# A change to a kernel

A Trainium2 kernel in raw Bass for eight cores. Each change is traced through the code before it is run; then its result is given, and at the end why.

## The inputs

From the reference program:

~~~python
kernel_name = 'mk_seq_postln_d1_jaxref_1024_c6b7c8'
~~~

The reference program's inputs, by name, type and shape, before any split over the cores:

~~~text
L0_attn_x: float32 [8, 2048, 1024]
L0_attn_Wq: float32 [1024, 1024]
L0_attn_bq: float32 [1024]
L0_attn_Wk: float32 [1024, 1024]
L0_attn_bk: float32 [1024]
L0_attn_Wv: float32 [1024, 1024]
L0_attn_bv: float32 [1024]
L0_attn_Wo: float32 [1024, 1024]
L0_attn_bo: float32 [1024]
L0_attn_Wrf: float32 [1, 16, 64, 64]
L0_ffn_base_W: float32 [1024, 1024]
L0_ffn_base_b: float32 [1024]
L0_ffn_disc_mu: float32 [8, 1024]
L0_ffn_disc_sigma: float32 [8, 1024]
L0_ffn_down_W: float32 [8, 1024, 64]
L0_ffn_down_b: float32 [8, 64]
L0_ffn_up_W: float32 [8, 64, 1024]
L0_ffn_up_b: float32 [8, 1024]
L0_ffn_conv_W: float32 [8, 1024, 1024]
L0_ffn_conv_b: float32 [8, 1024]
~~~

## The kernel

This version passes the check below. Parts that the changes do not touch are left out, as marked.

~~~python
from contextlib import ExitStack
import numpy as np
import concourse.bass as bass
import concourse.mybir as mybir
from concourse.bass_utils import run_bass_kernel_spmd
F32 = mybir.dt.float32
BF16 = mybir.dt.bfloat16
AF = mybir.ActivationFunctionType
ALU = mybir.AluOpType
AX = mybir.AxisListType
NCORES = 8
L = 2048
D = 1024
C = 8
LT = 16
E = 8
EPS_ATTN = 1e-6
EPS_LN = 1e-5
W3_H = 0
W3_MSEL = 2048
W3_WD = 3072
W3_WU = 3584
W3_CB = 4104
W3_BB = 3072
Y_MSTAT = 3072
Y_MCOLS = 3312
Y_LTERM = 3328
Y_DISC = 3456
Y_MTMP = 3648
S_EX = 1
S_T = 2
S_DEN = 3
S_LN = 4
S_WO = 7
S_ADD = 8
S_RS = 9
S_AP = 10
S_X2T = 11
NSTEP = S_X2T + 31
NST = 6
HELD = (6, 7, 8)
LAST = [6, 7, 8, 0, 9, 1, 10, 2, 11, 3, 12, 13, 4, 14, 15, 5]
PART = (3, 7, 11, 14, 15)
BSTEP = [33, 34, 35, 36, 37, 38, 39, 40]
def build_program():
    nc = bass.Bass("TRN2", target_bir_lowering=False)
    def din(name, shape, dt=F32):
        return nc.dram_tensor(name, shape, dt, kind="ExternalInput").ap()
# ... lines 49 to 69 left out
    out = nc.dram_tensor("out", [L, D], F32, kind="ExternalOutput").ap()
    out_t = out.rearrange("(t p) d -> t p d", p=128)
    with ExitStack() as ctx:
        def sb(name, shape, dt=BF16):
            return ctx.enter_context(nc.sbuf_tensor(name, shape, dt))
        def pst(name):
            return ctx.enter_context(nc.psum_tensor(name, [128, 512], F32))
        xt = sb("xt", [128, 16384])
        xr = sb("xr", [128, 16384])
        ekr = sb("ekr", [128, 16384])
        w1 = sb("w1", [128, 8192])
        w2 = sb("w2", [128, 8192])
        w3 = sb("w3", [128, 8192])
        w4 = sb("w4", [128, 8192])
        yt = sb("yt", [128, 8192])
        gt = sb("gt", [128, 8192])
        kring = sb("kring", [128, 3072])
        nring = sb("nring", [128, 1024])
# ... lines 88 to 95 left out
        dcol = sb("dcol", [128, 24], F32)
        dbf = sb("dbf", [128, 16])
        dprow = sb("dprow", [1, 128])
# ... lines 99 to 118 left out
        bias = ekr.bitcast(F32)[:, 4352:5376]
        bqw = gt[:, 4096:6144].rearrange("p (k c m) -> p k c m", k=2, c=C)
        pb = [pst(f"pb{i}") for i in range(8)]
        pbb = [p.bitcast(BF16) for p in pb]
        def sem(name):
            return ctx.enter_context(nc.semaphore(name))
# ... lines 125 to 144 left out
        y_mm = sem("y_mm")
# ... lines 146 to 148 left out
        n_mm = sem("n_mm")
        g_mm = sem("g_mm")
# ... lines 151 to 164 left out
        y_ev = sem("y_ev")
        g_eva = sem("g_eva")
# ... lines 167 to 177 left out
        v_eps = sem("v_eps")
        v_nz = sem("v_nz")
        k2_sq = sem("k2_sq")
        acc_r = sem("acc_r")
# ... lines 182 to 184 left out
        dblk_ev = sem("dblk_ev")
        nt_ev = sem("nt_ev")
        g_evv = sem("g_evv")
        v_disc = sem("v_disc")
        b_col = sem("b_col")
        a_ev = sem("a_ev")
        b_ev = sem("b_ev")
        mx_rd = sem("mx_rd")
        sub_ad = sem("sub_ad")
# ... lines 194 to 210 left out
        nmb = sem("nmb")
        phn = sem("phn")
        g_hone = sem("g_hone")
        def kt(i):
            return kring[:, (i % 3) * 512:(i % 3) * 512 + 512]
        def k2(i):
            return kring[:, 1536 + (i % 3) * 512:2048 + (i % 3) * 512]
        def lnd(i):
            return kring.bitcast(F32)[:, (i % 2) * 512:(i % 2) * 512 + 512]
        def rd(i):
            return kring[:, 2048 + (i % 2) * 512:2560 + (i % 2) * 512]
        def phi(i):
            return ekr[:, (i % 8) * 512:(i % 8) * 512 + 512]
        def eqr(i):
            return ekr[:, 4096 + (i % 3) * 512:4608 + (i % 3) * 512]
        def subr(i):
            return ekr.bitcast(F32)[:, 2816 + (i % 3) * 512:3328 + (i % 3) * 512]
        def mxn(i):
            return mx[:, (i % 3) * 8:(i % 3) * 8 + 8]
        def dblk(c):
            return nring[:, c * 128:c * 128 + 128]
        def w0(c):
            return w0pb[:, c * 128:c * 128 + 128]
        def x2t(lt, kc):
            b = (lt // 4) * 4096 + kc * 512 + (lt % 4) * 128
            return xt[:, b:b + 128]
        G_EVA = [2, 3, 5, 6, 8, 9, 11, 12]
        G_EVV = [0, 1, 1, 2, 2, 3, 3, 4]
        def x2t_wait(e, lt):
            e.wait_ge(d_x2[lt % 2], 16 * (lt // 2 + 1))
            if lt >= 1:
                e.wait_ge(d_x2[(lt - 1) % 2], 16 * ((lt - 1) // 2 + 1))
        def ek4(i):
            ltb, c = divmod(i, 8)
            e = ekr[:, ltb * 4096:ltb * 4096 + 4096].rearrange("p (j f) -> p j f", j=4)
            return e[:, :, c * 128:c * 128 + 128]
        def lns(lt):
            return lnst[:, (lt % 4) * 20:(lt % 4) * 20 + 20]
        blk = ctx.enter_context(nc.Block())
        @blk.tensor
        def _(t):
            for i in range(33):
                if i < 32:
# ... lines 254 to 260 left out
                    for kc in range(C):
                        if i == 0 and kc % 2 == 0:
                            t.wait_ge(d_x0[kc // 2], 16)
                        mm = t.matmul(pb[i % 2][:, 0:512],
                                      w1[:, c * 1024 + kc * 128:c * 1024 + kc * 128 + 128],
                                      xt[:, ltb * 4096 + kc * 512:ltb * 4096 + kc * 512 + 512],
                                      start=(kc == 0), stop=(kc == C - 1))
                    mm.then_inc(k_mm, 1)
                if i >= 1:
                    n = i - 1
# ... lines 271 to 275 left out
                    for j in range(4):
                        o = pb[2 + n % 2][:, j * 128:j * 128 + 128]
                        t.matmul(o, kt(n)[:, j * 128:j * 128 + 128], w0(n % 8), start=True,
                                 stop=False)
                        mm = t.matmul(o, k2(n)[:, j * 128:j * 128 + 128], negmask_s[:],
                                      start=False, stop=True)
                    mm.then_inc(ek_mm, 1)
            t.wait_ge(ek_ex, 32)
            for g in range(16):
                half, kc = divmod(g, 8)
                if g >= 4:
                    t.wait_ge(y_ev, g - 3)
                for lt in range(LT):
                    if g == 0 and lt % 4 == 0:
                        t.wait_ge(d_xr[lt // 4], 16)
                    mm = t.matmul(pb[g % 4][:, 0:512],
                                  xr[:, lt * 1024 + kc * 128:lt * 1024 + kc * 128 + 128],
                                  ekr[:, lt * 1024 + half * 512:lt * 1024 + half * 512 + 512],
                                  start=(lt == 0), stop=(lt == LT - 1))
                mm.then_inc(y_mm, 1)
                if g == 1:
                    t.wait_ge(acc_a, 24)
                    t.wait_ge(d_const, 80)
                    for c in range(C):
                        mm = t.matmul(pb[4][:, c:c + 1], acc[:, c * 128:c * 128 + 128],
                                      onesf_s[:, 0:1], start=True, stop=True)
                    mm.then_inc(dcol_mm, 1)
                if g == 3:
                    t.wait_ge(d_ch, 1)
                    t.matmul(pb[5][:, 0:8], blk1_s[:], dcol[:, 0:8], start=True,
                             stop=True).then_inc(z_mm, 1)
                if g == 5:
                    t.wait_ge(d_ch, 5)
                    t.wait_ge(d_ident, 16)
                    for c in range(C):
                        t.matmul(pb[6 + c // 4][0:1, (c % 4) * 128:(c % 4) * 128 + 128],
                                 dbf[:, c:c + 1], identb_s[:], start=True, stop=True)
                    t.matmul(pb[4][0:1, 128:256], dbf[:, 8:9], identb_s[:], start=True,
                             stop=True).then_inc(drow_mm, 1)
                if g >= 8:
                    for i in (2 * g - 16, 2 * g - 15):
# ... lines 317 to 320 left out
                        if i >= 2:
                            t.wait_ge(a_ev, i - 1)
                        for j in range(4):
                            wb = (qh * 4 + j) * 1024 + qk * 128
                            mm = t.matmul(pb[6 + i % 2][:, j * 128:j * 128 + 128],
                                          w2[:, wb:wb + 128], w0(qh * 4 + j), start=True,
                                          stop=True)
                        mm.then_inc(a_mm, 1)
            t.wait_ge(b_col, 2)
            for c in range(C):
                o = pb[4 + c // 4][:, (c % 4) * 128:(c % 4) * 128 + 128]
                t.matmul(o, bqw[:, 0, c, :], w0(c), start=True, stop=False)
                mm = t.matmul(o, bqw[:, 1, c, :], w0(c), start=False, stop=True)
            mm.then_inc(b_mm, 1)
            t.wait_ge(d_wv, 16)
            t.wait_ge(d_wo, 16)
            t.wait_ge(d_rows, 16)
            t.wait_ge(drow_ev, 1)
            t.wait_ge(y_ev, 16)
            for s in range(C + 2):
                if s < C:
                    nb = pb[(0, 1, 6)[s % 3]]
                    if s == 2:
                        t.wait_ge(a_ev, 15)
                    if s >= 3:
                        t.wait_ge(nt_ev, s - 2)
                    for kc in range(C):
                        b = kc * 1024 + s * 128
                        t.matmul(nb[:, 0:128], w3[:, b:b + 128], yt[:, b:b + 128],
                                 start=(kc == 0), stop=False)
                    t.matmul(nb[:, 0:128], kring[0:1, s * 128:s * 128 + 128],
                             kring[0:1, 2048 + s * 128:2176 + s * 128],
                             start=False, stop=True).then_inc(n_mm, 1)
                if s >= 2:
                    c = s - 2
                    t.wait_ge(nt_ev, c + 1)
                    if c == 1:
                        t.wait_ge(b_ev, 1)
                    if c >= 2:
                        t.wait_ge(g_eva, G_EVA[c - 2])
                        if c % 2 == 1:
                            t.wait_ge(g_evv, G_EVV[c - 2])
                    for half in range(2):
                        o = pb[2 + 2 * (c % 2) + half][:, 0:512]
                        mm = t.matmul(o, nring[:, c * 128:c * 128 + 128],
                                      w4[:, c * 1024 + half * 512:c * 1024 + half * 512 + 512],
                                      start=True, stop=(c > 0))
                        if c == 0:
                            mm = t.matmul(o, dprow[:],
                                          kring[0:1, 1024 + half * 512:1536 + half * 512],
                                          start=False, stop=True)
                        mm.then_inc(g_mm, 1)
            def base(lt, oh, bank, alone):
                for kc in range(C):
                    wb = kc * 1024 + oh * 512
                    mm = t.matmul(bank[:, 0:512], x2t(lt, kc), w2[:, wb:wb + 512],
                                  start=(kc == 0), stop=(alone and kc == C - 1))
                return mm
            def base_aside(lt, oh, bank):
                x2t_wait(t, lt)
                base(lt, oh, bank, True).then_inc(base_mm, 1)
            for g in range(NSTEP):
                n = g
                if n < 32:
                    lt, half = divmod(n, 2)
                    if n == 0:
                        t.wait_ge(a_ev, 16)
                        t.wait_ge(nt_ev, 8)
                    if n >= 2:
                        t.wait_ge(s_ad, n - 1)
                    for kc in range(C):
                        wb = kc * 1024 + half * 512
                        mm = t.matmul(pb[n % 2][:, 0:512], x2t(lt, kc), w1[:, wb:wb + 512],
                                      start=(kc == 0), stop=(kc == C - 1))
                    mm.then_inc(s_mm, 1)
                n = g - S_WO
                if 0 <= n < 32:
                    lt, half = divmod(n, 2)
                    t.wait_ge(phn, 2 * lt + 2)
                    if n == 0:
                        t.wait_ge(g_eva, 12)
                        t.wait_ge(g_evv, 4)
                    if n >= 2:
                        t.wait_ge(res_ad, n - 1)
                    for c in range(C):
                        mm = t.matmul(pb[5 + half][:, 0:512],
                                      phi(2 * lt + c // 4)[:, (c % 4) * 128:(c % 4) * 128 + 128],
                                      gt[:, c * 1024 + half * 512:c * 1024 + half * 512 + 512],
                                      start=(c == 0), stop=(c == C - 1))
                    mm.then_inc(wo_mm, 1)
                if g in BSTEP:
                    i = BSTEP.index(g)
                    if i == 0:
                        t.wait_ge(d_wbase, 16)
                        t.wait_ge(s_ad, 32)
                    if i >= 2:
                        t.wait_ge(st_ad, i - 1)
                    base_aside(i // 2, i % 2, pb[i % 2])
                n = g - S_DEN
                if 0 <= n < 32:
                    if n == 0:
                        t.wait_ge(dblk_ev, 1)
                    t.wait_ge(d_t[n % 3], 16 * (n // 3 + 1))
                    if n >= 1:
                        t.wait_ge(den_ln, n)
                    for j in range(4):
                        mm = t.matmul(pb[4][:, j * 128:j * 128 + 128], dblk((n % 2) * 4 + j),
                                      phi(n)[:, j * 128:j * 128 + 128], start=True, stop=True)
                    mm.then_inc(den_mm, 1)
                if g == NSTEP - 1:
                    base_aside(4, 0, pb[2])
            def held(i, oh):
                base(HELD[i], oh, pb[2 * i + oh], False)
            base_aside(4, 1, pb[3])
            t.wait_ge(den_ln, 32)
            base_aside(5, 0, pb[4])
            t.wait_ge(res_ad, 32)
            base_aside(5, 1, pb[5])
            t.wait_ge(st_ad, 8)
            held(0, 0)
            t.wait_ge(l_ch, 4)
            t.matmul(pb[6][:, 0:8], onesf_s[:], lsum[:, 0:8], start=True,
                     stop=True).then_inc(loss_mm, 1)
            held(0, 1)
            t.wait_ge(st_ad, 10)
# ... lines 446 to 450 left out
            for ltb in range(4):
                if ltb >= 2:
                    t.wait_ge(h_ev, ltb - 1)
                for kc in range(C):
                    mm = t.matmul(pb[6 + ltb % 2][0:64, 0:512],
                                  w3[:, W3_WD + kc * 64:W3_WD + kc * 64 + 64],
                                  xt[:, ltb * 4096 + kc * 512:ltb * 4096 + kc * 512 + 512],
                                  start=(kc == 0), stop=(kc == C - 1))
                mm.then_inc(h_mm, 1)
            t.wait_ge(st_ad, 12)
            held(2, 0)
# ... lines 462 to 464 left out
            for kc in range(C):
                if kc % 2 == 0:
                    t.wait_ge(d_wct[kc // 2], 16)
                for oh in range(2):
                    mm = t.matmul(pb[6 + oh][0:65, 0:512],
                                  w3[:, W3_WU + kc * 65:W3_WU + kc * 65 + 65],
                                  wc[:, kc * 1024 + oh * 512:kc * 1024 + oh * 512 + 512],
                                  start=(kc == 0), stop=(kc == C - 1))
            mm.then_inc(m_mm, 1)
            for i, lt in enumerate(LAST):
                if i >= 4:
                    t.wait_ge(o_ap, i - 3)
                for oh in range(2):
                    bank = pb[2 * (i % 4) + oh]
                    if lt >= NST:
                        if lt not in HELD:
                            base(lt, oh, bank, False)
                        t.matmul(bank[:, 0:512], identb_s[:],
                                 xr[:, lt * 1024 + oh * 512:lt * 1024 + oh * 512 + 512],
                                 start=False, stop=False)
                    if i == 0 and oh == 0:
                        t.wait_ge(m_ev, 1)
                        t.wait_ge(mb_ad, 1)
                        t.wait_ge(g_hone, 1)
                    mm = t.matmul(bank[:, 0:512], w3[0:65, W3_H + lt * 128:W3_H + lt * 128 + 128],
                                  w3[0:65, W3_MSEL + oh * 512:W3_MSEL + oh * 512 + 512],
                                  start=(lt < NST), stop=True)
                mm.then_inc(out_mm, 1)
        @blk.scalar
        def _(a):
            a.preload_act_table_set("natural_log_exp_and_others")
            a.wait_ge(d_const, 80)
            for i in range(33):
                if i < 32:
                    a.wait_ge(k_mm, i + 1)
                    if i >= 3:
                        a.wait_ge(ek_mm, i - 2)
                    a.activation(kt(i), pb[i % 2][:, 0:512], AF.Identity,
                                 bias=smallsb[:, 8 + i % 8:9 + i % 8], scale=1.0).then_inc(k_ev, 1)
                if i >= 1:
                    n = i - 1
                    a.wait_ge(ek_mm, n + 1)
                    a.activation(ek4(n), pb[2 + n % 2][:].rearrange("p (j f) -> p j f", j=4),
                                 AF.Exp, bias=0.0, scale=1.0).then_inc(ek_ex, 1)
            for g in range(16):
                half, kc = divmod(g, 8)
                a.wait_ge(y_mm, g + 1)
                a.activation(yt[:, kc * 1024 + half * 512:kc * 1024 + half * 512 + 512],
                             pb[g % 4][:, 0:512], AF.Identity, bias=0.0,
                             scale=1.0).then_inc(y_ev, 1)
            a.wait_ge(b_mm, 1)
            for half in range(2):
                x = a.activation(bias[:, half * 512:half * 512 + 512], pb[4 + half][:, 0:512],
                                 AF.Identity, bias=0.0, scale=1.0)
            x.then_inc(b_ev, 1)
            for c in range(C):
                for half in range(2 - c % 2):
                    a.wait_ge(g_mm, 2 * c + half + 1)
                    a.activation(gt[:, c * 1024 + half * 512:c * 1024 + half * 512 + 512],
                                 pb[2 + 2 * (c % 2) + half][:, 0:512], AF.Identity, bias=0.0,
                                 scale=1.0).then_inc(g_eva, 1)
            a.wait_ge(v_eps, 1)
            for g in range(NSTEP):
                n = g - S_LN
                if 0 <= n < 32:
                    a.wait_ge(den_mm, n + 1)
                    a.activation(lnd(n), pb[4][:, 0:512], AF.Ln, bias=0.0,
                                 scale=1.0).then_inc(den_ln, 1)
                    a.wait_ge(den_ln, n + 1)
                    if n >= 2:
                        a.wait_ge(phn, n - 1)
                    a.activation(rd(n), lnd(n), AF.Exp, bias=0.0, scale=-1.0).then_inc(rden, 1)
                n = g - S_EX
                if 0 <= n < 32:
                    a.wait_ge(sub_ad, n + 1)
                    if n >= 3:
                        a.wait_ge(d_t[n % 3], 16 * (n // 3))
                    a.activation(eqr(n), subr(n), AF.Exp, bias=0.0, scale=1.0).then_inc(eq_ex, 1)
                lt, odd = divmod(g - S_AP, 2)
                if 0 <= lt < LT and odd == 0:
                    ls = lns(lt)
                    a.wait_ge(nma, lt + 1)
                    a.activation(xr[:, lt * 1024:lt * 1024 + 512], zst[lt % 3][:, 0:512],
                                 AF.Identity, bias=ls[:, 16:17], scale=ls[:, 15:16])
                    a.activation(xr[:, lt * 1024 + 512:lt * 1024 + 1024],
                                 zst[lt % 3][:, 512:1024], AF.Identity, bias=ls[:, 16:17],
                                 scale=ls[:, 15:16]).then_inc(x2_ap, 1)
                lt, odd = divmod(g - S_RS, 2)
                if 0 <= lt < LT and odd == 0:
                    ls = lns(lt)
                    a.wait_ge(aga, lt + 1)
                    a.activation(ls[:, 14:15], ls[:, 13:14], AF.Ln, bias=epscol[:],
                                 scale=1.0).then_inc(lna, 1)
                    a.wait_ge(lna, lt + 1)
                    a.activation(ls[:, 15:16], ls[:, 14:15], AF.Exp, bias=0.0,
                                 scale=-0.5).then_inc(rsa, 1)
            a.wait_ge(v_bd, 3)
            for ltb in range(4):
                a.wait_ge(h_mm, ltb + 1)
                a.activation(w3[0:64, W3_H + ltb * 512:W3_H + ltb * 512 + 512],
                             pb[6 + ltb % 2][0:64, 0:512], AF.Relu, bias=bdcol[:],
                             scale=1.0).then_inc(h_ev, 1)
            a.wait_ge(m_mm, 1)
            a.activation(w3[0:64, W3_MSEL:W3_MSEL + 512], pb[6][0:64, 0:512], AF.Identity,
                         bias=0.0, scale=1.0)
            a.activation(w3[0:64, W3_MSEL + 512:W3_MSEL + 1024], pb[7][0:64, 0:512],
                         AF.Identity, bias=0.0, scale=1.0).then_inc(m_ev, 1)
            for s in range(LT + 1):
                if s >= 1:
# ... lines 574 to 578 left out
                    for oh in range(2):
                        x = a.activation(zst[i % 3][:, oh * 512:oh * 512 + 512],
                                         pb[2 * (i % 4) + oh][:, 0:512], AF.Identity,
                                         bias=ls[:, 16:17], scale=ls[:, 15:16])
                    x.then_inc(o_ap, 1)
                if s < LT:
                    ls = lns(s)
                    a.wait_ge(agb, s + 1)
                    a.activation(ls[:, 14:15], ls[:, 13:14], AF.Ln, bias=epscol[:],
                                 scale=1.0).then_inc(lnb, 1)
                    a.wait_ge(lnb, s + 1)
                    a.activation(ls[:, 15:16], ls[:, 14:15], AF.Exp, bias=0.0,
                                 scale=-0.5).then_inc(rsb, 1)
        @blk.vector
        def _(v):
            v.memset(epscol[:], EPS_LN).then_inc(v_eps, 1)
            v.memset(nring[:], 0.0).then_inc(v_nz, 1)
            v.wait_ge(d_const, 80)
            bq = smallsb[:, 0:8].unsqueeze(2).to_broadcast([128, 8, 128])
# ... lines 598 to 621 left out
            v.wait_ge(dcol_mm, 1)
            v.tensor_copy(dcol[:, 0:8], pb[4][:, 0:8]).then_inc(d_ch, 1)
            v.wait_ge(z_mm, 1)
            v.reciprocal(dcol[:, 8:16], pb[5][:, 0:8]).then_inc(d_ch, 1)
            v.wait_ge(d_ch, 2)
            v.tensor_mul(dcol[:, 16:24], dcol[:, 0:8], dcol[:, 8:16]).then_inc(d_ch, 1)
            v.wait_ge(d_ch, 3)
            v.tensor_scalar(dcol[:, 16:24], dcol[:, 16:24], EPS_ATTN, None,
                            ALU.add).then_inc(d_ch, 1)
            v.wait_ge(d_ch, 4)
            v.tensor_copy(dbf[:, 0:8], dcol[:, 0:8])
            v.tensor_copy(dbf[:, 8:16], dcol[:, 16:24]).then_inc(d_ch, 1)
            v.wait_ge(drow_mm, 1)
            v.tensor_copy(kring[0:1, 2048:2560], pb[6][0:1, 0:512])
            v.tensor_copy(kring[0:1, 2560:3072], pb[7][0:1, 0:512])
            v.tensor_scalar(dprow[:], pb[4][0:1, 128:256], 0.5, None,
                            ALU.mult).then_inc(drow_ev, 1)
            for i in range(16):
                v.wait_ge(a_mm, i + 1)
                v.tensor_copy(w1[:, i * 512:i * 512 + 512], pb[6 + i % 2][:, 0:512]).then_inc(a_ev, 1)
            for s in range(C + 2):
                if s < C:
                    c = s
                    nb = pb[(0, 1, 6)[s % 3]]
                    if c == 0:
                        v.wait_ge(v_nz, 1)
                    v.wait_ge(n_mm, c + 1)
                    v.tensor_scalar(nring[0:64, c * 128:c * 128 + 64], nb[0:64, 0:64],
                                    dcol[0:64, 8 + c:9 + c], None, ALU.mult)
                    v.tensor_scalar(nring[64:128, c * 128 + 64:c * 128 + 128],
                                    nb[64:128, 64:128], dcol[64:128, 8 + c:9 + c], None,
                                    ALU.mult).then_inc(nt_ev, 1)
                if s >= 2 and s % 2 == 1:
                    c = s - 2
                    v.wait_ge(g_mm, 2 * c + 2)
                    v.tensor_copy(gt[:, c * 1024 + 512:c * 1024 + 1024],
                                  pb[5][:, 0:512]).then_inc(g_evv, 1)
            v.wait_ge(g_mm, 16)
            for c in range(C):
                x = v.tensor_scalar(dblk(c), blk1_s[:], dcol[:, 16 + c:17 + c], None, ALU.mult)
            x.then_inc(dblk_ev, 1)
            def loss_weights():
                v.wait_ge(d_const, 80)
                mu3 = smallsb[:, 16:80].rearrange("p (c e) -> p c e", c=C)
                sg3 = smallsb[:, 80:144].rearrange("p (c e) -> p c e", c=C)
                mi3 = mtmp.rearrange("p (c e) -> p c e", c=C)
                v.tensor_mul(iv3[:, :, 0, :], sg3, sg3).then_inc(v_disc, 1)
                v.wait_ge(v_disc, 1)
                v.reciprocal(iv3[:, :, 0, :], iv3[:, :, 0, :]).then_inc(v_disc, 1)
                v.wait_ge(v_disc, 2)
                v.tensor_mul(mi3, mu3, iv3[:, :, 0, :]).then_inc(v_disc, 1)
                v.wait_ge(v_disc, 3)
                v.tensor_mul(iv3[:, :, 2, :], mu3, mi3).then_inc(v_disc, 1)
                v.tensor_scalar(iv3[:, :, 1, :], mi3, -2.0 / 1024.0, None, ALU.mult)
                v.wait_ge(v_disc, 4)
                v.tensor_scalar(iv3[:, :, 0, :], iv3[:, :, 0, :], 1.0 / 1024.0, None, ALU.mult)
                v.tensor_reduce(lsum[:, 8:16], iv3[:, :, 2, :].rearrange("p c e -> p e c"), AX.X,
                                ALU.add).then_inc(v_disc, 1)
                v.wait_ge(v_disc, 5)
                v.tensor_scalar(lsum[:, 8:16], lsum[:, 8:16], 1.0 / 1024.0, None,
                                ALU.mult).then_inc(v_disc, 1)
            iv3 = discw.rearrange("p (c k e) -> p c k e", c=C, k=3)
            def half_aside(i, b):
                lt, oh = divmod(i, 2)
                v.wait_ge(base_mm, i + 1)
                v.tensor_add(zf[lt][:, oh * 512:oh * 512 + 512], pb[b][:, 0:512],
                             xr[:, lt * 1024 + oh * 512:lt * 1024 + oh * 512 + 512]
                             ).then_inc(st_ad, 1)
            def moment(c, q):
                lo = PART[q - 1] + 1 if q else 0
                b = (lo // 4) * 4096 + c * 512 + (lo % 4) * 128
                x2t_wait(v, PART[q])
                v.bn_stats(mstat[:, c * 30 + q * 6:c * 30 + q * 6 + 6],
                           xt[:, b:b + (PART[q] + 1 - lo) * 128]).then_inc(mst_bn, 1)
            pending = []
            for g in range(NSTEP):
                lt, odd = divmod(g - S_AP, 2)
                if 0 <= lt < LT and odd == 0:
                    ls = lns(lt)
                    v.wait_ge(rsa, lt + 1)
                    v.scalar_tensor_tensor(ls[:, 16:17], ls[:, 12:13], -1.0, ls[:, 15:16],
                                           ALU.mult, ALU.mult).then_inc(nma, 1)
                n = g - S_ADD
                if 0 <= n < 32:
                    lt, half = divmod(n, 2)
                    z = zst[lt % 3][:, half * 512:half * 512 + 512]
                    ls = lns(lt)
                    v.wait_ge(wo_mm, n + 1)
                    if lt >= 3:
                        v.wait_ge(x2_ap, lt - 2)
                    v.tensor_add(z, pb[5 + half][:, 0:512],
                                 xr[:, lt * 1024 + half * 512:lt * 1024 + half * 512 + 512]
                                 ).then_inc(res_ad, 1)
                    v.wait_ge(res_ad, n + 1)
                    v.bn_stats(ls[:, half * 6:half * 6 + 6], z).then_inc(bna, 1)
                    if half == 1:
                        v.wait_ge(bna, n + 1)
                        v.bn_aggr(ls[:, 12:14], ls[:, 0:12]).then_inc(aga, 1)
                n = g
                if n < 32:
                    v.wait_ge(s_mm, n + 1)
                    if n == 0:
                        v.wait_ge(b_ev, 1)
                    if n >= 3:
                        v.wait_ge(eq_ex, n - 2)
                    v.tensor_add(subr(n), pb[n % 2][:, 0:512],
                                 bias[:, (n % 2) * 512:(n % 2) * 512 + 512]).then_inc(s_ad, 1)
                    v.wait_ge(s_ad, n + 1)
                    v.tensor_reduce(mxn(n), subr(n).rearrange("p (h f) -> p h f", h=8), AX.X,
                                    ALU.max, negate=True).then_inc(mx_rd, 1)
                if g == 2:
                    loss_weights()
                lt, odd = divmod(g - S_X2T - 1, 2)
                if 0 <= lt < LT and odd == 0:
                    if lt in PART:
                        pending.extend((c, PART.index(lt)) for c in range(C))
                n = len(pending) if g >= NSTEP - 1 else 1
                for c, q in pending[:n]:
                    moment(c, q)
                del pending[:n]
                if g - 1 in BSTEP:
                    half_aside(BSTEP.index(g - 1), BSTEP.index(g - 1) % 2)
            for c in range(C):
                moment(c, len(PART) - 1)
            v.wait_ge(mst_bn, 40)
            for c in range(C):
# ... lines 748 to 768 left out
            v.wait_ge(e_ch, 1)
            v.tensor_scalar(pick[:, 8:16], pb[6][:, 0:8], pick[:, 0:1], None,
                            ALU.is_equal).then_inc(e_ch, 1)
            v.wait_ge(e_ch, 2)
            v.scalar_tensor_tensor(pick[:, 16:24], pick[:, 8:16], -8.0, eidx_s[:], ALU.mult,
                                   ALU.add).then_inc(e_ch, 1)
            v.wait_ge(e_ch, 3)
            v.tensor_reduce(pick[:, 24:25], pick[:, 16:24], AX.X, ALU.min).then_inc(e_ch, 1)
            v.wait_ge(e_ch, 4)
            v.tensor_scalar(rowidx[:], pick[:, 24:25], 128.0, pidx_s[:], ALU.mult, ALU.add)
            v.tensor_copy(expidx[:], pick[:, 24:25]).then_inc(v_idx, 1)
            v.tensor_scalar(pick[0:64, 0:8], pick[0:64, 16:24], pick[0:64, 24:25], None,
                            ALU.is_equal).then_inc(v_bd, 1)
            v.wait_ge(v_bd, 1)
# ... lines 783 to 789 left out
            v.wait_ge(d_bb, 16)
            v.tensor_add(bb, bb, w3[64:65, W3_CB:W3_CB + 1024]).then_inc(v_cb, 1)
            v.wait_ge(m_mm, 1)
            v.wait_ge(v_cb, 1)
# ... lines 794 to 798 left out
            for s in range(LT + 1):
# ... lines 800 to 809 left out
                if s >= 1:
# ... lines 811 to 813 left out
                    v.scalar_tensor_tensor(ls[:, 16:17], ls[:, 12:13], -1.0, ls[:, 15:16],
                                           ALU.mult, ALU.mult).then_inc(nmb, 1)
                if s < LT:
                    ls = lns(s)
# ... lines 818 to 826 left out
        def _(sp):
            for dst, ext in ((smallsb, smalls), (onesf_s, onesf), (blk1_s, blk1),
                             (pidx_s, pidx), (eidx_s, eidx)):
                sp.dma_start(dst[:], ext).then_inc(d_const, 16)
            sp.wait_ge(n_mm, 8)
            sp.dma_start(bb, rows3[0:1, 2048:3072]).then_inc(d_bb, 16)
            for g in range(NSTEP):
# ... lines 834 to 840 left out
                lt, odd = divmod(g - S_X2T, 2)
                if 0 <= lt < LT and odd == 0:
                    sp.wait_ge(x2_ap, lt + 1)
                    if lt >= 2:
# ... lines 845 to 856 left out
        def _(g):
# ... lines 858 to 865 left out
                            ).then_inc(d_wk[i], 16)
            for i in range(1, 4):
                g.dma_start(xt[:, i * 4096:(i + 1) * 4096], xT[:, i * 4096:(i + 1) * 4096]
                            ).then_inc(d_xt[i - 1], 16)
            g.dma_start(identb_s[:], identb).then_inc(d_ident, 16)
            for i in range(4):
                g.dma_start(xr[:, i * 4096:(i + 1) * 4096].rearrange("p (t d) -> p t d", t=4),
                            xtok_t[:, i * 4:(i + 1) * 4, :]).then_inc(d_xr[i], 16)
            g.dma_start(w2[:], wq).then_inc(d_wq, 16)
            g.dma_start(w3[:], wv).then_inc(d_wv, 16)
            g.dma_start(w4[:], wo).then_inc(d_wo, 16)
            g.wait_ge(ek_mm, 32)
            g.dma_start(kring[0:1, 0:2048], rows3[0:1, 0:2048]).then_inc(d_rows, 16)
            g.wait_ge(a_mm, 16)
            g.dma_start(w2[:], wbase).then_inc(d_wbase, 16)
            g.wait_ge(n_mm, 8)
            g.memset(w3[64:65, W3_H:W3_H + 2048], 1.0).then_inc(g_hone, 1)
            g.wait_ge(g_hone, 1)
            for s in range(32 + S_LN):
                if s < 32:
                    s3 = subr(s).rearrange("p (h f) -> p h f", h=8)
                    g.wait_ge(mx_rd, s + 1)
                    g.tensor_add(s3, s3, mxn(s).unsqueeze(2).to_broadcast([128, 8, 64])
                                 ).then_inc(sub_ad, 1)
                n = s - S_LN
                if n >= 0:
                    g.wait_ge(rden, n + 1)
                    g.tensor_mul(phi(n), phi(n), rd(n)).then_inc(phn, 1)
            by_row = bass.IndirectOffsetOnAxis(ap=rowidx[:, 0:1], axis=0)
            g.wait_ge(wo_mm, 32)
            g.wait_ge(v_idx, 1)
            g.indirect_dma_start(w3[:, W3_WD:W3_WD + 512], None, downw, by_row
                                 ).then_inc(d_wd, 16)
            g.indirect_dma_start(w3[:, W3_WU:W3_WU + 520], None, wuaug, by_row
                                 ).then_inc(d_wu, 16)
            for i in range(4):
                g.indirect_dma_start(wc[:, i * 2048:(i + 1) * 2048], None, wct[i],
                                     by_row).then_inc(d_wct[i], 16)
            g.indirect_dma_start(w3[:, W3_CB:W3_CB + 1024], None, convb,
                                 bass.IndirectOffsetOnAxis(ap=expidx[:, 0:1], axis=0)
                                 ).then_inc(d_cb, 16)
    return nc
def _chunkT(wT):
    m = wT.shape[1]
    return np.ascontiguousarray(
        wT.reshape(8, 128, m).transpose(1, 0, 2).reshape(128, 8 * m))
def prep_inputs(inp):
# ... lines 913 to 940 left out
    aug = np.concatenate([upW.transpose(0, 2, 1),
                          upb[:, :, None]], axis=2)
    shared["wuaug"] = np.ascontiguousarray(
        aug.reshape(8, 8, 128, 65).transpose(0, 2, 1, 3).reshape(1024, 520))
# ... lines 945 to 973 left out
    shared["eidx"] = np.tile(np.arange(8, 16, dtype=f32), (128, 1))
# ... lines 975 to 986 left out
def kernel(**inputs):
    in_maps = prep_inputs(inputs)
    nc = build_program()
    res = run_bass_kernel_spmd(nc, in_maps, core_ids=list(range(NCORES)))
    return np.stack([np.asarray(r["out"], np.float32) for r in res.results], axis=0)
~~~

## The check

Each version is built for the chip and then run in the instruction-level simulator with its race detector on. The run must end, and the outputs must be finite and agree with the reference within bounds. A version can fail by a data race, a semaphore race, a deadlock, NaN or inf, wrong values, a read of memory that it has not written, or a refusal by the build. The simulator fills memory that was never written with NaN and refuses most reads of bytes that still belong to an earlier tile.

## Change 1, to the kernel above

~~~diff
--- before.py
+++ after.py
@@ -228,14 +228,12 @@
         def mxn(i):
             return mx[:, (i % 3) * 8:(i % 3) * 8 + 8]
         def dblk(c):
-            return nring[:, c * 128:c * 128 + 128]
+            return ekr[:, 10752 + c * 128:10880 + c * 128]
         def w0(c):
             return w0pb[:, c * 128:c * 128 + 128]
         def x2t(lt, kc):
             b = (lt // 4) * 4096 + kc * 512 + (lt % 4) * 128
             return xt[:, b:b + 128]
-        G_EVA = [2, 3, 5, 6, 8, 9, 11, 12]
-        G_EVV = [0, 1, 1, 2, 2, 3, 3, 4]
         def x2t_wait(e, lt):
             e.wait_ge(d_x2[lt % 2], 16 * (lt // 2 + 1))
             if lt >= 1:
@@ -336,40 +334,35 @@
             t.wait_ge(d_wo, 16)
             t.wait_ge(d_rows, 16)
             t.wait_ge(drow_ev, 1)
-            t.wait_ge(y_ev, 16)
-            for s in range(C + 2):
-                if s < C:
-                    nb = pb[(0, 1, 6)[s % 3]]
-                    if s == 2:
-                        t.wait_ge(a_ev, 15)
-                    if s >= 3:
-                        t.wait_ge(nt_ev, s - 2)
-                    for kc in range(C):
-                        b = kc * 1024 + s * 128
-                        t.matmul(nb[:, 0:128], w3[:, b:b + 128], yt[:, b:b + 128],
-                                 start=(kc == 0), stop=False)
-                    t.matmul(nb[:, 0:128], kring[0:1, s * 128:s * 128 + 128],
-                             kring[0:1, 2048 + s * 128:2176 + s * 128],
-                             start=False, stop=True).then_inc(n_mm, 1)
-                if s >= 2:
-                    c = s - 2
-                    t.wait_ge(nt_ev, c + 1)
-                    if c == 1:
-                        t.wait_ge(b_ev, 1)
-                    if c >= 2:
-                        t.wait_ge(g_eva, G_EVA[c - 2])
-                        if c % 2 == 1:
-                            t.wait_ge(g_evv, G_EVV[c - 2])
-                    for half in range(2):
-                        o = pb[2 + 2 * (c % 2) + half][:, 0:512]
-                        mm = t.matmul(o, nring[:, c * 128:c * 128 + 128],
-                                      w4[:, c * 1024 + half * 512:c * 1024 + half * 512 + 512],
-                                      start=True, stop=(c > 0))
-                        if c == 0:
-                            mm = t.matmul(o, dprow[:],
-                                          kring[0:1, 1024 + half * 512:1536 + half * 512],
-                                          start=False, stop=True)
-                        mm.then_inc(g_mm, 1)
+            def fold_n(c):
+                nb = pb[6 + c % 2]
+                if c == 0:
+                    t.wait_ge(y_ev, 16)
+                    t.wait_ge(a_ev, 16)
+                if c >= 2:
+                    t.wait_ge(nt_ev, c - 1)
+                for kc in range(C):
+                    b = kc * 1024 + c * 128
+                    t.matmul(nb[:, 0:128], w3[:, b:b + 128], yt[:, b:b + 128],
+                             start=(kc == 0), stop=False)
+                t.matmul(nb[:, 0:128], kring[0:1, c * 128:c * 128 + 128],
+                         kring[0:1, 2048 + c * 128:2176 + c * 128],
+                         start=False, stop=True).then_inc(n_mm, 1)
+            def fold_g(c):
+                t.wait_ge(nt_ev, c + 1)
+                if c >= 1:
+                    t.wait_ge(g_eva, c)
+                    t.wait_ge(g_evv, c)
+                for half in range(2):
+                    o = pb[2 + half][:, 0:512]
+                    mm = t.matmul(o, nring[:, c * 128:c * 128 + 128],
+                                  w4[:, c * 1024 + half * 512:c * 1024 + half * 512 + 512],
+                                  start=True, stop=(c > 0))
+                    if c == 0:
+                        mm = t.matmul(o, dprow[:],
+                                      kring[0:1, 1024 + half * 512:1536 + half * 512],
+                                      start=False, stop=True)
+                    mm.then_inc(g_mm, 1)
             def base(lt, oh, bank, alone):
                 for kc in range(C):
                     wb = kc * 1024 + oh * 512
@@ -385,7 +378,7 @@
                     lt, half = divmod(n, 2)
                     if n == 0:
                         t.wait_ge(a_ev, 16)
-                        t.wait_ge(nt_ev, 8)
+                        t.wait_ge(y_ev, 14)
                     if n >= 2:
                         t.wait_ge(s_ad, n - 1)
                     for kc in range(C):
@@ -393,13 +386,21 @@
                         mm = t.matmul(pb[n % 2][:, 0:512], x2t(lt, kc), w1[:, wb:wb + 512],
                                       start=(kc == 0), stop=(kc == C - 1))
                     mm.then_inc(s_mm, 1)
+                if g < 4:
+                    fold_n(2 * g)
+                if 1 <= g <= 4:
+                    fold_g(2 * g - 2)
+                if g < 4:
+                    fold_n(2 * g + 1)
+                if 1 <= g <= 4:
+                    fold_g(2 * g - 1)
                 n = g - S_WO
                 if 0 <= n < 32:
                     lt, half = divmod(n, 2)
                     t.wait_ge(phn, 2 * lt + 2)
                     if n == 0:
-                        t.wait_ge(g_eva, 12)
-                        t.wait_ge(g_evv, 4)
+                        t.wait_ge(g_eva, 8)
+                        t.wait_ge(g_evv, 8)
                     if n >= 2:
                         t.wait_ge(res_ad, n - 1)
                     for c in range(C):
@@ -420,6 +421,7 @@
                 if 0 <= n < 32:
                     if n == 0:
                         t.wait_ge(dblk_ev, 1)
+                        t.wait_ge(b_ev, 1)
                     t.wait_ge(d_t[n % 3], 16 * (n // 3 + 1))
                     if n >= 1:
                         t.wait_ge(den_ln, n)
@@ -517,14 +519,13 @@
                 x = a.activation(bias[:, half * 512:half * 512 + 512], pb[4 + half][:, 0:512],
                                  AF.Identity, bias=0.0, scale=1.0)
             x.then_inc(b_ev, 1)
-            for c in range(C):
-                for half in range(2 - c % 2):
-                    a.wait_ge(g_mm, 2 * c + half + 1)
-                    a.activation(gt[:, c * 1024 + half * 512:c * 1024 + half * 512 + 512],
-                                 pb[2 + 2 * (c % 2) + half][:, 0:512], AF.Identity, bias=0.0,
-                                 scale=1.0).then_inc(g_eva, 1)
             a.wait_ge(v_eps, 1)
             for g in range(NSTEP):
+                if 1 <= g <= 4:
+                    for c in (2 * g - 2, 2 * g - 1):
+                        a.wait_ge(g_mm, 2 * c + 1)
+                        a.activation(gt[:, c * 1024:c * 1024 + 512], pb[2][:, 0:512],
+                                     AF.Identity, bias=0.0, scale=1.0).then_inc(g_eva, 1)
                 n = g - S_LN
                 if 0 <= n < 32:
                     a.wait_ge(den_mm, n + 1)
@@ -639,24 +640,21 @@
             for i in range(16):
                 v.wait_ge(a_mm, i + 1)
                 v.tensor_copy(w1[:, i * 512:i * 512 + 512], pb[6 + i % 2][:, 0:512]).then_inc(a_ev, 1)
-            for s in range(C + 2):
-                if s < C:
-                    c = s
-                    nb = pb[(0, 1, 6)[s % 3]]
-                    if c == 0:
-                        v.wait_ge(v_nz, 1)
-                    v.wait_ge(n_mm, c + 1)
-                    v.tensor_scalar(nring[0:64, c * 128:c * 128 + 64], nb[0:64, 0:64],
-                                    dcol[0:64, 8 + c:9 + c], None, ALU.mult)
-                    v.tensor_scalar(nring[64:128, c * 128 + 64:c * 128 + 128],
-                                    nb[64:128, 64:128], dcol[64:128, 8 + c:9 + c], None,
-                                    ALU.mult).then_inc(nt_ev, 1)
-                if s >= 2 and s % 2 == 1:
-                    c = s - 2
-                    v.wait_ge(g_mm, 2 * c + 2)
-                    v.tensor_copy(gt[:, c * 1024 + 512:c * 1024 + 1024],
-                                  pb[5][:, 0:512]).then_inc(g_evv, 1)
-            v.wait_ge(g_mm, 16)
+            def scale_n(c):
+                nb = pb[6 + c % 2]
+                if c == 0:
+                    v.wait_ge(v_nz, 1)
+                v.wait_ge(n_mm, c + 1)
+                v.tensor_scalar(nring[0:64, c * 128:c * 128 + 64], nb[0:64, 0:64],
+                                dcol[0:64, 8 + c:9 + c], None, ALU.mult)
+                v.tensor_scalar(nring[64:128, c * 128 + 64:c * 128 + 128],
+                                nb[64:128, 64:128], dcol[64:128, 8 + c:9 + c], None,
+                                ALU.mult).then_inc(nt_ev, 1)
+            def take_g(c):
+                v.wait_ge(g_mm, 2 * c + 2)
+                v.tensor_copy(gt[:, c * 1024 + 512:c * 1024 + 1024], pb[3][:, 0:512]
+                              ).then_inc(g_evv, 1)
+            v.wait_ge(y_mm, 16)
             for c in range(C):
                 x = v.tensor_scalar(dblk(c), blk1_s[:], dcol[:, 16 + c:17 + c], None, ALU.mult)
             x.then_inc(dblk_ev, 1)
@@ -729,7 +727,15 @@
                     v.wait_ge(s_ad, n + 1)
                     v.tensor_reduce(mxn(n), subr(n).rearrange("p (h f) -> p h f", h=8), AX.X,
                                     ALU.max, negate=True).then_inc(mx_rd, 1)
-                if g == 2:
+                if g < 4:
+                    scale_n(2 * g)
+                if 1 <= g <= 4:
+                    take_g(2 * g - 2)
+                if g < 4:
+                    scale_n(2 * g + 1)
+                if 1 <= g <= 4:
+                    take_g(2 * g - 1)
+                if g == 5:
                     loss_weights()
                 lt, odd = divmod(g - S_X2T - 1, 2)
                 if 0 <= lt < LT and odd == 0:
@@ -878,9 +884,6 @@
             g.dma_start(kring[0:1, 0:2048], rows3[0:1, 0:2048]).then_inc(d_rows, 16)
             g.wait_ge(a_mm, 16)
             g.dma_start(w2[:], wbase).then_inc(d_wbase, 16)
-            g.wait_ge(n_mm, 8)
-            g.memset(w3[64:65, W3_H:W3_H + 2048], 1.0).then_inc(g_hone, 1)
-            g.wait_ge(g_hone, 1)
             for s in range(32 + S_LN):
                 if s < 32:
                     s3 = subr(s).rearrange("p (h f) -> p h f", h=8)
@@ -891,6 +894,11 @@
                 if n >= 0:
                     g.wait_ge(rden, n + 1)
                     g.tensor_mul(phi(n), phi(n), rd(n)).then_inc(phn, 1)
+                if s == 6:
+                    g.wait_ge(n_mm, 8)
+                    g.wait_ge(phn, n + 1)
+                    g.memset(w3[64:65, W3_H:W3_H + 2048], 1.0).then_inc(g_hone, 1)
+                    g.wait_ge(g_hone, 1)
             by_row = bass.IndirectOffsetOnAxis(ap=rowidx[:, 0:1], axis=0)
             g.wait_ge(wo_mm, 32)
             g.wait_ge(v_idx, 1)
~~~

### Trace

1. The hunks, in order.
- `dblk(c)` moves from `nring` to `ekr` columns 10752 to 11776; `G_EVA` and `G_EVV` go.
- Tensor: the fold loop becomes `fold_n` (banks 6, 7; `n_mm`) and `fold_g` (banks 2, 3; `g_mm`).
- Score n=0 waits `y_ev` 14 in place of `nt_ev` 8; the folds are called at g = 0..4; output n=0 waits `g_eva` 8 and `g_evv` 8; den n=0 adds `b_ev` 1.
- Scalar: eight first-half copies of `gt` move to g = 1..4 and read bank 2.
- Vector: `scale_n` and `take_g` are called at g = 0..4; `dblk` is built after `y_mm` 16; `loss_weights` moves to g = 5.
- Gpsimd: the `g_hone` memset moves to s = 6.

2. Does the new `dblk` overlap live parts of `ekr`? `phi` is 0..4096, `eqr` 4096..5632, `subr` is f32 2816..4352, that is 5632..8704, and `bias` is f32 4352..5376, that is 8704..10752. The new range starts exactly at 10752 and ends at 11776, below 16384. The exponentials that lay there are read by the Y matmuls, and `v.wait_ge(y_mm, 16)` stands before the write. The Trainium skill's TensorE page says matmuls complete in program order, so 16 covers all groups. The sums that reach `acc` finish before tensor's `acc_a` 24 at g=1, earlier than `y_mm` 16. Other aliases of `ekr` may stand in lines 99 to 118, which are left out; the printed names do not clash.

3. Who reads `dblk` first? Den n=0 at tensor g=3, behind `t.wait_ge(dblk_ev, 1)`. The increment sits on the last of eight vector writes, and the skill gives VectorE strict FIFO. The scalars `dcol[:, 16:24]` are settled by `d_ch` 4. `nring` now holds only the N blocks, so nothing overwrites a block that `fold_g(7)` still needs.

4. Is score n=0 safe with `y_ev` 14? Y group g uses bank g%4: the last use of bank 0 is g=12, of bank 1 g=13. Fourteen evictions cover both. The old fold used banks 0 and 1, which the new one does not. `w1` is covered by `a_ev` 16.

5. Banks 6 and 7. `fold_n(0)` waits `a_ev` 16, so both last A copies are out, and `drow` was read before those copies on vector. `fold_n(2)` waits `nt_ev` 1, `fold_n(3)` 2, `fold_n(7)` 6: each is the scale of the same bank's earlier block. The first of the two scales carries no increment, but it precedes the incrementing one in the vector FIFO. At g=7 output goes to banks 5 and 6; `fold_g(7)` has already waited `nt_ev` 8, so bank 6 is drained.

6. Banks 2 and 3. `fold_n(0)` waited `y_ev` 16, so Y groups 14 and 15 are out. `fold_g(c)` for c >= 1 waits `g_eva` c and `g_evv` c, so scalar has read bank 2 and vector bank 3 for every earlier block. Scalar waits 2c+1 and vector 2c+2 on `g_mm`, matching half 0 and half 1. Each of these semaphores has one incrementing engine. At the end both reach 8, as the output wait asks.

7. Banks 4 and 5. The B matmuls write them and scalar reads them into `bias`. Den n=0 writes bank 4, now after `b_ev` 1; output n=0 in bank 5 comes later on the same queue. This closes what the removed `b_ev` wait of block 1 protected.

8. Is there a cycle? Tensor g=0: score 0, `fold_n(0)`, `fold_n(1)`, with no wait on the loop. Vector g=0: score 0, scales 0 and 1, giving `nt_ev` 2. Tensor g=1: `fold_n(2)` needs 1, `fold_g(0)` 1, `fold_n(3)` 2, `fold_g(1)` needs `g_eva` 1 and `g_evv` 1. Scalar g=1 copies block 0 on `g_mm` 1; vector g=1 scales 2, takes 0, scales 3, takes 1. The order matches tensor's. Scalar then copies block 1 on `g_mm` 3 and does EX 0 on `sub_ad` 1, which gpsimd gives from `mx_rd` 1.

9. Middle trip g=3. Vector needs `eq_ex` 1, from scalar g=1. Tensor runs `fold_n(6)` on `nt_ev` 5, `fold_g(4)` on 4 and 4, `fold_n(7)` on 6, `fold_g(5)` on 5 and 5; scalar's block 4 copy at g=3 gives the fifth, vector's `take_g(4)` the other. SP waits `n_mm` 8 before its loop; that is reached before den 0 asks for `d_t[0]`. So SP's late start does not lock tensor.

10. Last fold trip g=4. Vector's score 4 needs `eq_ex` 2, from scalar g=2. `fold_g(6)` needs 6 and 6, which g=3 gave; `fold_g(7)` needs `g_eva` 7 and `g_evv` 7, from block 6 at g=4. Scalar copies blocks 6 and 7 before LN 0; tensor's den 1 wants `den_ln` 1 only after `fold_g(7)`. Scalar's EX 3 wants `d_t[0]`, whose source `eq_ex` 1 and `n_mm` 8 exist; SP's own lines are left out in part. No cycle shows.

11. Does `kring` lose its rows too early? `lnd(0)` covers bf16 0..1024, `lnd(1)` 1024..2048, `rd` 2048..3072, over the rows that `fold_n` and `fold_g(0)` read. The first write, LN 0, waits `den_mm` 1, issued on tensor after `fold_n(7)` and `fold_g(0)`. In-order matmul completion closes it.

12. `gt` holds `bqw` at 4096..6144, read by the B matmuls. Scalar has waited `b_mm`, and `take_g` waits a `g_mm` increment later on tensor. All pieces of `gt` are written before output n=0.

13. `loss_weights` at vector g=5: the constants `Y_DISC` and `Y_MTMP` suggest storage in `yt`. `scale_n(7)` at g=3 waited `n_mm` 8, the last read of `yt`, so the alias is safe; the first `zst` write is at g=8. Left at g=2 it would have run too early, which the move answers.

14. The memset at s=6: n=2, gpsimd waits `n_mm` 8 and its own `phn` 3, reachable from `rden` 3. It clears row 64 of `w3` after the last `fold_n` read. Tensor reads it far later behind `g_hone` 1. Output 0 needs `phn` 2, already given. The operand is SBUF, legal for the engine. SP's bias row goes to other columns of `w3`, also after `n_mm` 8.

15. Weighing: the riskiest new access is `dblk` in `ekr`, closed by `v.wait_ge(y_mm, 16)` and the exact end of `bias`; only an unseen alias could spoil it. The interleaved waits close by hand. The forecast is that the version passes.

Verdict before the run: it passes the check (chance of passing: 85 in 100).

### Result

The version passed the check. It also gave the right result on a Trainium2 chip.

## Why change 1 passed

A near version failed with a data race:

~~~text
PsumBankConflict: PSUM bank conflict (core 0): PE WRITE(pb0) and the earlier Activation READ(pb0) both use PSUM bank 0, partitions 0-31, and nothing orders them: the earlier instruction is Activation instruction #77 and engine PE is only synchronized with Activation instructions through #76.
Prior Instruction I-2589 : ACT Activation out=[dt.bfloat16@yt_set+4608:[[8192, 128], [1, 512]]] in=[dt.float32@pb0_set:[[512, 128], [1, 512]], 0, 1, 0] func=ActivationFunctionType.Identity  update:S[y_ev]++1
[cut]
~~~

From that version to this one:

~~~diff
--- before.py
+++ after.py
@@ -379,4 +379,5 @@
                     if n == 0:
                         t.wait_ge(a_ev, 16)
+                        t.wait_ge(y_ev, 14)
                     if n >= 2:
                         t.wait_ge(s_ad, n - 1)
@@ -884,7 +885,4 @@
             g.wait_ge(a_mm, 16)
             g.dma_start(w2[:], wbase).then_inc(d_wbase, 16)
-            g.wait_ge(n_mm, 8)
-            g.memset(w3[64:65, W3_H:W3_H + 2048], 1.0).then_inc(g_hone, 1)
-            g.wait_ge(g_hone, 1)
             for s in range(32 + S_LN):
                 if s < 32:
@@ -897,4 +895,9 @@
                     g.wait_ge(rden, n + 1)
                     g.tensor_mul(phi(n), phi(n), rd(n)).then_inc(phn, 1)
+                if s == 6:
+                    g.wait_ge(n_mm, 8)
+                    g.wait_ge(phn, n + 1)
+                    g.memset(w3[64:65, W3_H:W3_H + 2048], 1.0).then_inc(g_hone, 1)
+                    g.wait_ge(g_hone, 1)
             by_row = bass.IndirectOffsetOnAxis(ap=rowidx[:, 0:1], axis=0)
             g.wait_ge(wo_mm, 32)
~~~

The riskiest edit is at score n=0, which writes `pb[0]`. The old wait `t.wait_ge(nt_ev, 8)` goes, and the fold that used to stand before the loop now runs after score 0, so its `t.wait_ge(y_ev, 16)` no longer precedes the write. Before that point the last Y trip, g=15, waits `y_ev` g-3 = 12, so Tensor knows of groups 0 to 11 only. Bank 0 is last used by group 12 and bank 1 by group 13. `a_ev` 16 counts Vector copies and says nothing of Activation's reads for groups 12 and 13.

The near version lacked `t.wait_ge(y_ev, 14)`. Its message names the Activation read of `pb0` into `yt` at +4608. For half 1, kc 4 that is 4·1024 + 512, which is group 12. Fourteen evictions cover groups 12 and 13. The rule is in the message: same bank, different engines, nothing ordering them. The PSUM skill page says such a collision is a hardware error.

Moving the fold also makes Tensor, Scalar, Vector and Pool depend on each other in g = 0..4; that order has no cycle, since Pool now reaches `sub_ad` 1 without first waiting `n_mm` 8.

The trace in hindsight. Step 4 decided it: banks 0 and 1 end at groups 12 and 13, so `y_ev` 14 suffices; the near version's message confirms group 12 in bank 0; group 13 in bank 1 follows from the code. Steps 6 to 10 recount correctly, and so do the waits of step 5. One detail of step 5 is false: at g=7 the output goes to bank 5 only, and bank 6 is first written at g=8; the argument is unaffected.

False, in step 14: "It clears row 64". The memset writes 1.0 into that row, columns 0 to 2048; the ordering argument there is unaffected.

Step 2's `acc` timing, step 13's `yt` aliases and step 14's bias row placement rest on left-out lines. Step 10 also leaves SP's loop partly unseen. The pass settles these for the simulator, and the chip result was right. Whether `loss_weights` at g=2 would have failed, as step 13 says, was not run.

To carry over. When a block of matmuls moves later on the Tensor queue, check for each PSUM bank rewritten ahead of it whether the moved block's waits had ordered that bank's last reader, and whether the remaining waits count that reader's engine far enough.
